# A change to a kernel

A Trainium2 kernel in raw Bass. Each change is traced through the code before it is run; then its result is given, and at the end why.

## The inputs

From the reference program:

~~~python
kernel_name = 'mk_conv_preact_d2_conv_nchw512_r2_f55387'
~~~

The reference program's inputs, by name, type and shape:

~~~text
x: float32 [16, 256, 32, 32]
L0_conv_conv_w: float32 [64, 256, 1, 1]
L0_conv_conv_b: float32 [64]
L0_conv_conv_k_w: float32 [1, 2, 1, 1]
L0_conv_conv_k_b: float32 [1]
L0_conv_conv_k2_w: float32 [1, 2, 1, 1]
L0_conv_conv_k2_b: float32 [1]
L0_conv_conv_kernel_w: float32 [25, 1, 1, 1]
L0_conv_conv_kernel_b: float32 [25]
L0_conv_conv_kernel2_w: float32 [9, 1, 1, 1]
L0_conv_conv_kernel2_b: float32 [9]
L0_conv_adap_bias: float32 [64]
L0_conv_atrous_bias: float32 [64]
L0_conv_fuse_w: float32 [256, 128, 1, 1]
L0_conv_fuse_b: float32 [256]
L1_conv_Wq: float32 [256, 256]
L1_conv_Wkv: float32 [512, 256]
L1_conv_Wout_w: float32 [256, 256]
L1_conv_Wout_b: float32 [256]
L1_conv_rel_h: float32 [31, 16]
L1_conv_rel_w: float32 [31, 16]
~~~

## The kernel

This version passes the check below.

~~~python
from contextlib import ExitStack
import numpy as np
import concourse.bass as bass
from concourse import mybir
F32 = mybir.dt.float32
BF16 = mybir.dt.bfloat16
ALU = mybir.AluOpType
ACT = mybir.ActivationFunctionType
AX = mybir.AxisListType
N, C, H, W = 16, 256, 32, 32
HW = H * W
HALF = HW // 2
NC2 = C // 128
CM = 64
GROUP = 8
EPS = 1e-5
BATCH = 4
BATCHES = N // BATCH
PAIRS = N // 2
PITCH = W + 2
PLANE = (H // 2 + 1) * PITCH
RING = 12
CG, NG = 8, 8
DX = 5
SLOTS = 2 * DX
KP = SLOTS * CG
PASSES = 3
KINDS = 4
TERMS = PASSES * KINDS
SPAN = (H // 2 + 2) * PITCH
RUN = SPAN - 2
GSET = 4 * SPAN
GRING, WRING = 3, 3
QUAD = 32
WSET = PASSES * 4 * QUAD
VALS = 2 * 4 * TERMS
WIN = 16
KEYS = WIN * WIN
IN0, IN1 = 8, 24
CHAINS = ((0, 1, 2, 3), (4, 5, 6, 7), (8, 9, 10, 11), (12, 13), (14,), (15,))
CHAIN_OF = {n: b for b, images in enumerate(CHAINS) for n in images}
EARLY = 3
LATE_AT = 3
BY_VECTOR = ((N - 2, 1), (N - 1, 1))
STATS = [4 * (n + 1) for n in range(N - 2)] + [4 * N - 6, 4 * N - 4]
CONST = 128 + 8 + 8
LOADC = 256 + 80 + 8
def build(nc, x, first, loads, fusion, tables, wkv, wout_t, out):
    with ExitStack() as ctx:
        def sb(name, shape, dt=F32):
            return ctx.enter_context(nc.sbuf_tensor(name, shape, dt))
        def pb(name, size):
            return ctx.enter_context(nc.psum_tensor(name, [128, size], F32))
        def sem(name):
            return ctx.enter_context(nc.semaphore(name))
        xs = sb("xs", [128, N * NC2 * HW])
        fc = sb("fc", [128, 2 + RING * PLANE + PITCH + 2])
        gs = sb("gs", [128, GRING * GSET])
        wd = sb("wd", [128, WRING * WSET])
        y = sb("y", [128, HW])
        cst = sb("cst", [128, CONST])
        used = [2 * GSET]
        def early(*shape):
            size = int(np.prod(shape))
            used[0] += size
            ap = gs[:, used[0] - size:used[0]]
            names = "abcde"[:len(shape)]
            return ap.rearrange(f"p ({' '.join(names)}) -> p {' '.join(names)}", **dict(zip(names, shape)))
        wv, wot, ldc, tm, gx = early(512), early(512), early(LOADC), early(5 * 2 * TERMS), early(NG * N)
        bst, sq = early(BATCH, NC2, 2, 6), early(BATCHES * 4)
        gmean, gneg, gvar, rstd, cenx = (early(BATCHES, BATCH, NC2) for _ in range(5))
        gm, gmr = early(NC2, N), early(BATCHES, NC2, BATCH)
        gmat, eye, sel, gmask = cst[:, 0:128], cst[0:KP, 128:136], ldc[0:CM, 256:336], ldc[0:CM, 336:344]
        cw = ldc[:, 0:256].rearrange("p (c m) -> p c m", c=NC2)
        cb, yb, fb, wb, own, other = (cst[:, a:b] for a, b in (
            (136, 137), (137, 138), (138, 140), (140, 142), (142, 143), (143, 144)))
        fw = sb("fw", [128, 2 * C])
        wk, bk, mix_a, mix_c, mix_d = (tm[0:KP, 2 * TERMS * i:2 * TERMS * (i + 1)] for i in range(5))
        awq = sb("awq", [128, 2 * TERMS])
        cwq = sb("cwq", [128, 2 * TERMS])
        dtq = sb("dtq", [128, 2 * TERMS])
        dall = sb("dall", [128, VALS])
        vals = sb("vals", [128, 2 * VALS])
        gr = sb("gr", [128, NG * N])
        gsum = sb("gsum", [128, NG])
        nwb1 = sb("nwb1", [128, NC2])
        nwb2 = sb("nwb2", [128, NC2])
        wbk = sb("wbk", [128, NC2])
        mv = sb("mv", [128, N, NC2, 2])
        fbias = sb("fbias", [128, N])
        acc = sb("acc", [128, N, NC2, 2])
        blk = sb("blk", [128, N * NC2, 3, 3])
        minus_half = sb("minus_half", [128, NC2 * BATCH])
        b6 = sb("b6", [128, 2, 2, 6])
        mvl = sb("mvl", [128, 2, 2])
        at = sb("at", [128, NC2 * C])
        chain = [sb(f"chain{b}", [128, 216]) for b in range(2)]
        def part(b, o, size):
            return chain[b % 2][:, o:o + size]
        cmean, cneg, cvar, crstd, cshift = ([part(b, 8 * i, 8) for b in range(2)] for i in range(5))
        wrow, wsum, cen, gnw, vec = ([part(b, o, n) for b in range(2)]
                                     for o, n in ((40, 48), (88, 32), (120, 32), (152, 32), (184, 32)))
        wlate = sb("wlate", [128, NC2 * BATCH * CM])
        wsc = [t.rearrange("p (c j m) -> p c j m", c=NC2, j=BATCH)
               for t in (y[:, 0:512], y[:, 512:1024], y[:, 0:512], wlate[:, :])]
        junkl = [wd[:, 512 * b:512 * (b + 1)].bitcast(BF16) for b in range(2)]
        junk = sb("junk", [128, HW], BF16)
        py = [pb(f"py{b}", HW) for b in range(2)]
        pf = pb("pf", NC2 * HW)
        s_const = sem("first_constants_loaded")
        s_fw = sem("fusion_weights_loaded")
        s_tm = sem("tap_tables_loaded")
        s_x = [sem(f"x_loaded{n}") for n in range(N + 1)]
        s_attw = sem("attention_weights_loaded")
        s_gs = [sem(f"shifted_copies_loaded{b}") for b in range(GRING)]
        s_dve = sem("dve_step")
        s_pool = sem("pool_step")
        s_half = sem("minus_half_ready")
        s_bias = sem("statistic_biases_ready")
        s_zero = sem("pads_zeroed")
        s_gin = sem("channel_stats_ready")
        s_xs = sem("x_sums_ready")
        s_gout = sem("group_stats_done")
        s_var = sem("variance_ready")
        s_rstd = sem("rstd_ready")
        s_gmr = sem("shift_ready")
        s_wsc = sem("scaled_weights_ready")
        s_pbias = sem("shift_product_done")
        s_fbias = sem("f_bias_ready")
        s_fmm = sem("f_products_done")
        s_fev = sem("f_stored")
        s_gm = sem("pixel_means_ready")
        s_ybias = sem("fusion_bias_product_done")
        s_fb = sem("fusion_bias_ready")
        s_gmm = sem("g_product_done")
        s_gx = sem("g_spread")
        s_rep = sem("g_copied_to_slots")
        s_gall = sem("g_and_d_ready")
        s_wd0 = sem("first_weights_ready")
        s_wd = sem("weights_ready")
        s_taps = sem("taps_done")
        s_ya = sem("first_half_stored")
        s_y = sem("y_ready")
        s_fuse = sem("fusion_done")
        s_res = sem("x1_part_ready")
        s_stat = sem("x1_statistic_done")
        s_statd = sem("x1_statistic_done_by_vector")
        s_blk = sem("block_sums_ready")
        s_atm = sem("attention_product_done")
        s_at = sem("attention_matrix_ready")
        s_grp = sem("x1_group_sums_done")
        s_cvar = sem("x1_variance_ready")
        s_gnw = sem("window_means_ready")
        s_att = sem("inner_vectors_done")
        s_vec = sem("inner_vectors_stored")
        s_inner = sem("inner_blocks_added")
        s_innerd = sem("inner_blocks_added_by_vector")
        s_store = sem("stored")
        def x1(n, c):
            return xs[:, (n * NC2 + c) * HW:(n * NC2 + c + 1) * HW]
        def image(ap):
            return ap.rearrange("p (r c) -> p r c", c=W)
        def channel_values(t):
            return t.rearrange("p (s j q o) -> p s j q o", s=2, j=PASSES, q=4)
        def table(t, s):
            return t[0:KP, TERMS * s:TERMS * (s + 1)].rearrange("p (j o) -> p j o", j=PASSES).unsqueeze(2).to_broadcast(
                [KP, PASSES, 4, KINDS])
        def per_group(ap):
            return ap.unsqueeze(1).unsqueeze(3).to_broadcast([KP, PASSES, 4, KINDS])
        def g_of(n, s):
            return per_group(gr[0:KP, 4 * N * s + n:4 * N * (s + 1):N])
        def diagonals(h, j0, j1):
            return wd[0:KP, h % WRING * WSET + 128 * j0:h % WRING * WSET + 128 * j1].rearrange("p (t m) -> p t m", m=CG)
        def spread(v, h, j0, j1):
            o = 4 * TERMS * (h % 2)
            return v[:, o + 16 * j0:o + 16 * j1].unsqueeze(2).to_broadcast([KP, 16 * (j1 - j0), CG])
        def eyes(j0, j1):
            return eye.unsqueeze(1).to_broadcast([KP, 16 * (j1 - j0), CG])
        def by_parity(ap):
            return ap.rearrange("p (a t w) -> p t a w", t=2, w=W)
        GSUMS, SHIFT, GPIX, GREP, YBIAS = 0, HALF, 3 * HALF, 3 * HALF + 32, 3 * HALF + 160
        def small(b):
            if b >= EARLY:
                return py[(b - EARLY) % 2][:, 0:HALF]
            return py[CHAINS[b][-1] % 2][:, 0:HALF]
        def products(b):
            if b >= EARLY:
                return py[(b - EARLY) % 2][:, HALF:HW]
            return py[(CHAINS[b][-1] + 1) % 2][:, 0:HALF]
        def quad(r):
            return slice(QUAD * r, QUAD * (r + 1))
        LO, HI = slice(0, 64), slice(64, 128)
        x_v = x.rearrange("n (c p) h w -> p (n c) (h w)", p=128)
        out_v = out.rearrange("n (c p) h w -> p (n c) (h w)", p=128)
        def add_inner(engine, n):
            b = CHAIN_OF[n]
            size = len(CHAINS[b])
            v = vec[b % 2][:, 0:8 * size].rearrange("p (c j w) -> p c j w", c=NC2, j=size)
            j = n - CHAINS[b][0]
            for c in range(NC2):
                img = image(x1(n, c))
                for k in range(2):
                    rows = img[:, IN0 + 8 * k:IN0 + 8 * k + 8, IN0:IN1].rearrange("p r (b c) -> p r b c", b=2)
                    vecs = v[:, c, j, 2 * k:2 * k + 2].unsqueeze(1).unsqueeze(3)
                    ins = engine.tensor_tensor(rows, rows, vecs.to_broadcast([128, 8, 2, 8]), ALU.add)
            return ins
        block = ctx.enter_context(nc.Block())
        @block.sync
        def _(sp):
            for n in range(N - 1):
                sp.dma_start(xs[:, n * NC2 * HW:(n + 1) * NC2 * HW].rearrange("p (c f) -> p c f", c=NC2),
                             x_v[:, n * NC2:(n + 1) * NC2, :]).then_inc(s_x[n], 16)
            for c in range(NC2):
                sp.dma_start(x1(N - 1, c), x_v[:, (N - 1) * NC2 + c, :]).then_inc(s_x[N - 1 + c], 16)
            sp.dma_start(wv.rearrange("p (k c) -> p k c", k=2),
                         wkv[C:2 * C, :].rearrange("(k p) c -> p k c", p=128)).then_inc(s_attw, 16)
            sp.dma_start(wot.rearrange("p (k o) -> p k o", k=2),
                         wout_t.rearrange("(k p) o -> p k o", p=128)).then_inc(s_attw, 16)
            sp.wait_ge(s_zero, 3)
            def copies(h):
                n, part_ = h // 2, h % 2
                sp.wait_ge(s_fev, n + 1)
                if h == 2:
                    sp.wait_ge(s_atm, 1)
                    sp.wait_ge(s_wsc, BATCHES)
                if h >= GRING:
                    sp.wait_ge(s_taps, h - GRING + 1)
                for q in range(4):
                    rows = fc[4 * part_ + q:128:NG, n % RING * PLANE:n % RING * PLANE + RUN]
                    step = rows.ap[0][0]
                    src = bass.AP(rows.tensor, rows.offset, [[step, 2 * CG], [1, DX], [1, RUN]])
                    o = h % GRING * GSET + q * SPAN
                    sp.dma_start(gs[0:KP, o:o + RUN], src).then_inc(s_gs[h % GRING], 16)
            def store_rows(n, r0, r1):
                src = xs[:, n * NC2 * HW:(n + 1) * NC2 * HW].rearrange("p (c f) -> p c f", c=NC2)
                sp.dma_start(out_v[:, n * NC2:(n + 1) * NC2, r0 * W:r1 * W],
                             src[:, :, r0 * W:r1 * W]).then_inc(s_store, 16)
            def outer(n):
                sp.wait_ge(s_res, 4 * n + 4)
                store_rows(n, 0, IN0)
                store_rows(n, IN1, H)
            def inner(n):
                if n < N - 2:
                    sp.wait_ge(s_inner, n + 1)
                else:
                    sp.wait_ge(s_innerd, n - (N - 3))
                store_rows(n, IN0, IN1)
            copies(0)
            copies(1)
            sp.dma_start(fw[:, :], fusion).then_inc(s_fw, 16)
            for n in range(1, N):
                copies(2 * n)
                copies(2 * n + 1)
                if n >= 3:
                    outer(n - 3)
                for b, images in enumerate(CHAINS):
                    if n - images[-1] in (5, 6):
                        for m in images[2 * (n - images[-1] - 5):][:2]:
                            inner(m)
            for n in range(N - 3, N):
                outer(n)
            for m in range(CHAINS[2][0], N):
                inner(m)
            sp.wait_ge(s_store, 16 * 3 * N)
        @block.gpsimd
        def _(pool):
            steps = [0]
            def link(ins):
                steps[0] += 1
                ins.then_inc(s_pool, 1)
                pool.wait_ge(s_pool, steps[0])
            pool.memset(minus_half[:, :], -0.5).then_inc(s_half, 1)
            pool.memset(fc[:, 0:2 + RING * PLANE].rearrange("p (r c) -> p r c", c=2)[:, 0::PITCH // 2, :],
                        0.0).then_inc(s_zero, 1)
            pool.memset(fc[:, 2:2 + RING * PLANE].rearrange("p (i f) -> p i f", i=RING)[:, :, 0:W], 0.0).then_inc(s_zero, 1)
            pool.memset(fc[:, 2 + RING * PLANE:], 0.0).then_inc(s_zero, 1)
            pool.wait_ge(s_half, 1)
            pool.wait_ge(s_const, 32)
            for k in range(BATCHES):
                pool.wait_ge(s_var, k + 1)
                pool.tensor_tensor(rstd[:, k].rearrange("p j c -> p (j c)"), gvar[:, k].rearrange("p j c -> p (j c)"),
                                   minus_half[:, :], ALU.pow).then_inc(s_rstd, 1)
                pool.wait_ge(s_rstd, k + 1)
                pool.tensor_tensor(gmr[:, k].rearrange("p c j -> p j c"), gmean[:, k], rstd[:, k],
                                   ALU.mult).then_inc(s_gmr, 1)
                if k == 2:
                    pool.wait_ge(s_fmm, BATCH)
                pool.tensor_tensor(wsc[k], cw[:, :, 0:CM].unsqueeze(2).to_broadcast([128, NC2, BATCH, CM]),
                                   rstd[:, k].rearrange("p j c -> p c j").unsqueeze(3).to_broadcast(
                                       [128, NC2, BATCH, CM]), ALU.mult).then_inc(s_wsc, 1)
            pool.wait_ge(s_gall, 1)
            def weights(n):
                if n == 2:
                    pool.wait_ge(s_wd0, 3)
                v = vals[0:KP, VALS * (n % 2):VALS * (n % 2 + 1)]
                for s in range(2):
                    ins = pool.tensor_tensor(channel_values(v)[:, s], table(awq, s), g_of(n, s), ALU.mult)
                link(ins)
                link(pool.tensor_tensor(v, v, dall[0:KP, :], ALU.add))
                link(pool.tensor_scalar(v, v, 0.0, None, ALU.max))
                for h in (2 * n, 2 * n + 1):
                    if h >= WRING:
                        pool.wait_ge(s_taps, h - WRING + 1)
                    pool.tensor_tensor(diagonals(h, 0, PASSES), spread(v, h, 0, PASSES), eyes(0, PASSES),
                                       ALU.mult).then_inc(s_wd, 1)
            def window_means(b):
                images = CHAINS[b]
                size = len(images)
                jc = NC2 * size
                blocks = blk[:, NC2 * images[0]:NC2 * (images[-1] + 1)]
                rows = wrow[b % 2][:, 0:6 * jc].rearrange("p (m a b) -> p m a b", a=2, b=3)
                sums = wsum[b % 2][:, 0:4 * jc].rearrange("p (m a b) -> p m a b", a=2, b=2)
                shift = cshift[b % 2][:, 0:jc]
                cens = cen[b % 2][:, 0:4 * jc]
                pool.wait_ge(s_cvar, b + 1)
                pool.tensor_tensor(crstd[b % 2][:, 0:jc], cvar[b % 2][:, 0:jc], minus_half[:, 0:jc], ALU.pow)
                pool.tensor_tensor(shift.rearrange("p (j c) -> p j c", c=NC2),
                                   cmean[b % 2][:, 0:jc].rearrange("p (j c) -> p j c", c=NC2),
                                   wbk[:, :].unsqueeze(1).to_broadcast([128, size, NC2]), ALU.add)
                pool.wait_ge(s_blk, images[-1] + 1)
                link(pool.tensor_tensor(rows, blocks[:, :, 0:2, :], blocks[:, :, 1:3, :], ALU.add))
                link(pool.tensor_tensor(sums, rows[:, :, :, 0:2], rows[:, :, :, 1:3], ALU.add))
                link(pool.tensor_tensor(cens.rearrange("p (m w) -> p m w", w=4),
                                        wsum[b % 2][:, 0:4 * jc].rearrange("p (m w) -> p m w", w=4),
                                        shift.unsqueeze(2).to_broadcast([128, jc, 4]), ALU.subtract))
                pool.tensor_tensor(gnw[b % 2][:, 0:4 * jc].rearrange("p (c j w) -> p j c w", c=NC2, j=size),
                                   cens.rearrange("p (j c w) -> p j c w", c=NC2, j=size),
                                   crstd[b % 2][:, 0:jc].rearrange("p (j c) -> p j c", c=NC2).unsqueeze(3).to_broadcast(
                                       [128, size, NC2, 4]), ALU.mult).then_inc(s_gnw, 1)
            def inner(n):
                pool.wait_ge(s_vec, CHAIN_OF[n] + 1)
                add_inner(pool, n).then_inc(s_inner, 1)
            weights(1)
            for p in range(1, N):
                if p + 1 < N:
                    weights(p + 1)
                for b, images in enumerate(CHAINS[:EARLY]):
                    if images[-1] + 3 == p:
                        window_means(b)
                    if p - images[-1] in (4, 5):
                        for n in images[2 * (p - images[-1] - 4):][:2]:
                            inner(n)
            inner(CHAINS[EARLY][0] - 2)
            window_means(EARLY)
            inner(CHAINS[EARLY][0] - 1)
            for n in CHAINS[EARLY]:
                inner(n)
            window_means(EARLY + 1)
            window_means(EARLY + 2)
        @block.scalar
        def _(act):
            act.dma_start(cst[:, :], first).then_inc(s_const, 16)
            act.dma_start(ldc, loads).then_inc(s_const, 16)
            act.dma_start(tm[0:KP], tables).then_inc(s_tm, 16)
            sums = [0]
            def x_sum(n, c):
                act.wait_ge(s_x[n + c] if n == N - 1 else s_x[n], 16)
                for e, (func, scale) in enumerate(((ACT.Copy, 1.0 / HW), (ACT.Square, HW ** -0.5))):
                    m = sums[0]
                    sums[0] += 1
                    if m >= 2:
                        act.wait_ge(s_xs, m - 1)
                    act.activation(junkl[m % 2], x1(n, c), func, scale=scale,
                                   accum_out=mv[:, n, c, e:e + 1]).then_inc(s_xs, 1)
            def f_bias(k):
                act.wait_ge(s_pbias, k + 1)
                act.activation(fbias[:, BATCH * k:BATCH * (k + 1)], pf[:, SHIFT + BATCH * k:SHIFT + BATCH * (k + 1)],
                               ACT.Identity, scale=-1.0, bias=cb).then_inc(s_fbias, 1)
            def store_f(k, j):
                n = BATCH * k + j
                src = (pf[:, 0:HW] if k == BATCHES - 1 else py[j // 2][:, :])[:, j % 2 * HALF:(j % 2 + 1) * HALF]
                act.wait_ge(s_fmm, n + 1)
                act.wait_ge(s_fbias, k + 1)
                o = 2 + n % RING * PLANE + PITCH
                dst = fc[:, o:o + PLANE - PITCH].rearrange("p (r c) -> p r c", c=PITCH)[:, :, 0:W]
                act.activation(dst, image(src), ACT.Relu, bias=fbias[:, n:n + 1]).then_inc(s_fev, 1)
            act.wait_ge(s_const, 32)
            act.wait_ge(s_zero, 3)
            for k in range(BATCHES):
                x_sum(BATCH * k + 1, 0)
                x_sum(BATCH * k + 1, 1)
                if k == BATCHES - 1:
                    x_sum(N - 1, 0)
                if k:
                    f_bias(k - 1)
                    for j in range(BATCH):
                        store_f(k - 1, j)
                if k < BATCHES - 1:
                    x_sum(BATCH * k + 3, 0)
            act.wait_ge(s_atm, 1)
            act.activation(at[:, :], pf[:, HW:HW + NC2 * C], ACT.Copy).then_inc(s_at, 1)
            f_bias(BATCHES - 1)
            def store_first(n):
                act.wait_ge(s_taps, 2 * n + 1)
                if n:
                    act.wait_ge(s_fuse, 4 * n)
                for t, mine in enumerate((own, other)):
                    act.activation(y[:, t * HALF:(t + 1) * HALF], py[n % 2][:, 0:HALF], ACT.Copy,
                                   scale=mine).then_inc(s_ya, 1)
            def late_f(first_):
                for h in range(2 * first_, 2 * first_ + 4):
                    act.wait_ge(s_gs[h % GRING], 64 * (h // GRING + 1))
                for j in range(first_, first_ + 2):
                    store_f(BATCHES - 1, j)
            stats = [0]
            def statistics(n, c):
                act.wait_ge(s_res, 4 * n + 2 * c + 2)
                for e, (func, scale, bias) in enumerate(((ACT.Identity, KEYS / HW, nwb1),
                                                         (ACT.Square, KEYS * HW ** -0.5, nwb2))):
                    m = stats[0]
                    stats[0] += 1
                    if m:
                        act.wait_ge(s_stat, m)
                    act.activation(junk[:, :], x1(n, c), func, scale=scale, bias=bias[:, c:c + 1],
                                   accum_out=acc[:, n, c, e:e + 1]).then_inc(s_stat, 1)
            act.wait_ge(s_bias, 1)
            for n in range(N):
                if n == LATE_AT + 1:
                    late_f(2)
                store_first(n)
                if n == 0:
                    late_f(0)
                if n >= 1:
                    for c in range(NC2):
                        if (n - 1, c) not in BY_VECTOR:
                            statistics(n - 1, c)
            statistics(N - 1, 0)
        @block.vector
        def _(dve):
            steps = [0]
            def link(ins):
                steps[0] += 1
                ins.then_inc(s_dve, 1)
                dve.wait_ge(s_dve, steps[0])
            def x_stats(n, cs):
                for c in cs:
                    dve.wait_ge(s_x[n + c] if n == N - 1 else s_x[n], 16)
                    for h in range(2):
                        ins = dve.bn_stats(bst[:, n % BATCH, c, h, :], x1(n, c)[:, h * HALF:(h + 1) * HALF])
                link(ins)
                for c in cs:
                    ins = dve.bn_aggr(mv[:, n, c, :], bst[:, n % BATCH, c, :, :].rearrange("p h s -> p (h s)"))
                link(ins)
            def squares(k):
                m = mv[:, BATCH * k:BATCH * k + 3:2, :, :]
                s = sq[:, 4 * k:4 * k + 4].rearrange("p (j c) -> p j c", c=NC2)
                link(dve.tensor_tensor(s, m[:, :, :, 0], m[:, :, :, 0], ALU.mult))
                dve.tensor_tensor(m[:, :, :, 1], m[:, :, :, 1], s, ALU.add)
            def last_square(k):
                m = mv[:, BATCH * k + 3, 1, :]
                dve.scalar_tensor_tensor(out=m[:, 1:2], in0=m[:, 0:1], scalar=m[:, 0:1], in1=m[:, 1:2],
                                         op0=ALU.mult, op1=ALU.add).then_inc(s_gin, 1)
            def variance(k):
                dve.wait_ge(s_gout, k + 1)
                out2 = pf[:, GSUMS + 16 * k:GSUMS + 16 * (k + 1)].rearrange("p (j c s) -> p j c s", j=BATCH, c=NC2)
                link(dve.tensor_copy(gmean[:, k], out2[:, :, :, 0]))
                link(dve.scalar_tensor_tensor(out=gneg[:, k], in0=gmean[:, k], scalar=-1.0, in1=gmean[:, k],
                                              op0=ALU.mult, op1=ALU.mult))
                dve.scalar_tensor_tensor(out=gvar[:, k], in0=out2[:, :, :, 1], scalar=EPS, in1=gneg[:, k],
                                         op0=ALU.add, op1=ALU.add).then_inc(s_var, 1)
                link(dve.tensor_tensor(cenx[:, k], mv[:, BATCH * k:BATCH * (k + 1), :, 0], gmean[:, k], ALU.subtract))
            def pixel_means(k):
                dve.wait_ge(s_rstd, k + 1)
                dve.tensor_tensor(gm[:, :, BATCH * k:BATCH * (k + 1)].rearrange("p c j -> p j c"), cenx[:, k],
                                  rstd[:, k], ALU.mult).then_inc(s_gm, 1)
            def constants():
                dve.wait_ge(s_tm, 16)
                dve.wait_ge(s_const, 32)
                dve.tensor_scalar(nwb1[:, :], wb, -1.0 * KEYS / HW, None, ALU.mult)
                dve.tensor_scalar(nwb2[:, :], wb, -1.0 * KEYS * HW ** -0.5, None, ALU.mult)
                dve.tensor_scalar(wbk[:, :], wb, float(KEYS), None, ALU.mult).then_inc(s_bias, 1)
                dt = dtq[0:KP, :]
                dve.tensor_tensor(awq[0:KP, :], wk, mix_a, ALU.mult)
                dve.scalar_tensor_tensor(out=cwq[0:KP, :], in0=wk, scalar=1.0 / N, in1=mix_c, op0=ALU.mult, op1=ALU.mult)
                link(dve.tensor_tensor(dt, mix_a, mix_c, ALU.add))
                link(dve.tensor_tensor(dt, dt, bk, ALU.mult))
                dve.tensor_tensor(dt, dt, mix_d, ALU.add)
                link(dve.tensor_tensor(fb, fb, wb, ALU.add))
            for k in range(BATCHES):
                x_stats(BATCH * k, (0, 1))
                if k:
                    variance(k - 1)
                x_stats(BATCH * k + 2, (0, 1))
                if k:
                    pixel_means(k - 1)
                squares(k)
                x_stats(BATCH * k + 3, (1,))
                last_square(k)
                if k == 0:
                    constants()
            variance(BATCHES - 1)
            pixel_means(BATCHES - 1)
            dve.wait_ge(s_gmm, 1)
            dve.scalar_tensor_tensor(out=gx[0:CM].rearrange("p (g n) -> p g n", g=NG),
                                     in0=pf[0:CM, GPIX:GPIX + N].unsqueeze(1).to_broadcast([CM, NG, N]),
                                     scalar=cb[0:CM, :], in1=gmask.unsqueeze(2).to_broadcast([CM, NG, N]),
                                     op0=ALU.add, op1=ALU.mult).then_inc(s_gx, 1)
            dve.wait_ge(s_rep, 1)
            link(dve.tensor_scalar(gr[0:KP, :], pf[0:KP, GREP:GREP + NG * N], 0.0, None, ALU.max))
            v0 = vals[0:KP, 0:VALS]
            da = dall[0:KP, :]
            vs, ds = channel_values(v0), channel_values(da)
            dve.tensor_tensor(vs[:, 0], table(awq, 0), g_of(0, 0), ALU.mult)
            link(dve.reduce_sum(gsum[0:KP, :], gr[0:KP, :].rearrange("p (g n) -> p g n", g=NG), AX.X))
            dve.tensor_tensor(vs[:, 1], table(awq, 1), g_of(0, 1), ALU.mult)
            for s in range(2):
                ins = dve.tensor_tensor(ds[:, s], table(cwq, s), per_group(gsum[0:KP, 4 * s:4 * s + 4]), ALU.mult)
            link(ins)
            for s in range(2):
                ins = dve.tensor_tensor(ds[:, s], ds[:, s], table(dtq, s), ALU.add)
            ins.then_inc(s_gall, 1)
            dve.wait_ge(s_gall, 1)
            link(dve.tensor_tensor(v0, v0, da, ALU.add))
            for h, j0, j1 in ((0, 0, 1), (0, 1, PASSES), (1, 0, PASSES)):
                dve.scalar_tensor_tensor(out=diagonals(h, j0, j1), in0=spread(v0, h, j0, j1), scalar=0.0,
                                         in1=eyes(j0, j1), op0=ALU.max, op1=ALU.mult).then_inc(s_wd0, 1)
            def residual(n):
                for c in range(NC2):
                    rows = by_parity(x1(n, c))
                    for t in range(2):
                        bank = 2 * c + t
                        dve.wait_ge(s_fuse, 4 * n + bank + 1)
                        dve.scalar_tensor_tensor(out=rows[:, t], in0=image(pf[:, bank * HALF:(bank + 1) * HALF]),
                                                 scalar=fb[:, c:c + 1], in1=rows[:, t], op0=ALU.add,
                                                 op1=ALU.add).then_inc(s_res, 1)
            def merge(n):
                dve.wait_ge(s_taps, 2 * n + 2)
                for t, mine in enumerate((other, own)):
                    half = y[:, t * HALF:(t + 1) * HALF]
                    dve.wait_ge(s_ya, 2 * n + t + 1)
                    dve.scalar_tensor_tensor(out=half, in0=py[n % 2][:, HALF:HW], scalar=mine, in1=half,
                                             op0=ALU.mult, op1=ALU.add).then_inc(s_y, 1)
            def block_sums(n, cs=(0, 1)):
                dve.wait_ge(s_res, 4 * n + 4)
                for c in cs:
                    v = image(x1(n, c))[:, 4:28, 4:28]
                    for a in range(3):
                        ins = dve.reduce_sum(blk[:, n * NC2 + c, a, :],
                                             v[:, 8 * a:8 * a + 8, :].rearrange("p r (b c) -> p b r c", b=3), AX.XY)
                if 1 in cs:
                    ins.then_inc(s_blk, 1)
            def statistics(n, c):
                k = BY_VECTOR.index((n, c))
                dve.wait_ge(s_res, 4 * n + 2 * c + 2)
                for h in range(2):
                    ins = dve.bn_stats(b6[:, k, h, :], x1(n, c)[:, h * HALF:(h + 1) * HALF])
                link(ins)
                link(dve.bn_aggr(mvl[:, k, :], b6[:, k, :, :].rearrange("p h s -> p (h s)")))
                a = acc[:, n, c, :]
                link(dve.tensor_scalar(a[:, 0:1], mvl[:, k, 0:1], float(KEYS), wbk[:, c:c + 1], ALU.mult, ALU.subtract))
                link(dve.tensor_scalar(mvl[:, k, 1:2], mvl[:, k, 1:2], float(KEYS * KEYS), None, ALU.mult))
                dve.scalar_tensor_tensor(out=a[:, 1:2], in0=a[:, 0:1], scalar=a[:, 0:1], in1=mvl[:, k, 1:2],
                                         op0=ALU.mult, op1=ALU.add).then_inc(s_statd, 1)
            def group_variance(b):
                jc = NC2 * len(CHAINS[b])
                sums = small(b)
                dve.wait_ge(s_grp, b + 1)
                if b >= 2:
                    dve.wait_ge(s_inner, CHAINS[b - 2][-1] + 1)
                link(dve.tensor_copy(cmean[b % 2][:, 0:jc], sums[:, 0:2 * jc:2]))
                link(dve.scalar_tensor_tensor(out=cneg[b % 2][:, 0:jc], in0=cmean[b % 2][:, 0:jc], scalar=-1.0,
                                              in1=cmean[b % 2][:, 0:jc], op0=ALU.mult, op1=ALU.mult))
                dve.scalar_tensor_tensor(out=cvar[b % 2][:, 0:jc], in0=sums[:, 1:2 * jc:2], scalar=EPS * KEYS * KEYS,
                                         in1=cneg[b % 2][:, 0:jc], op0=ALU.add, op1=ALU.add).then_inc(s_cvar, 1)
            def inner_vectors(b):
                size = 8 * len(CHAINS[b])
                dve.wait_ge(s_att, b + 1)
                dve.tensor_copy(vec[b % 2][:, 0:size], products(b)[:, 0:size]).then_inc(s_vec, 1)
            merge(0)
            dve.wait_ge(s_ybias, 1)
            dve.tensor_tensor(fb, pf[:, YBIAS:YBIAS + NC2], fb, ALU.add).then_inc(s_fb, 1)
            dve.wait_ge(s_fb, 1)
            for n in range(N):
                for b, images in enumerate(CHAINS[:EARLY]):
                    if images[-1] + 2 == n:
                        group_variance(b)
                    if images[-1] + 3 == n:
                        inner_vectors(b)
                if n == N - 1:
                    group_variance(EARLY)
                    statistics(N - 2, 1)
                residual(n)
                if n < N - 1:
                    merge(n + 1)
                    block_sums(n)
            inner_vectors(EARLY)
            statistics(N - 1, 1)
            group_variance(EARLY + 1)
            block_sums(N - 1, (0,))
            inner_vectors(EARLY + 1)
            block_sums(N - 1, (1,))
            group_variance(EARLY + 2)
            dve.wait_ge(s_vec, EARLY + 2)
            add_inner(dve, N - 2).then_inc(s_innerd, 1)
            inner_vectors(EARLY + 2)
            dve.wait_ge(s_vec, EARLY + 3)
            add_inner(dve, N - 1).then_inc(s_innerd, 1)
        @block.tensor
        def _(pe):
            pe.wait_ge(s_const, 32)
            def groups(k):
                pe.wait_ge(s_gin, k + 1)
                pe.wait_ge(s_xs, 6 * (k + 1))
                pe.matmul(pf[:, GSUMS + 16 * k:GSUMS + 16 * (k + 1)], gmat, mv[:, BATCH * k:BATCH * (k + 1)].rearrange("p j c s -> p (j c s)"),
                          start=True, stop=True).then_inc(s_gout, 1)
            def shifts(k):
                pe.wait_ge(s_gmr, k + 1)
                if k:
                    pe.wait_ge(s_fbias, k)
                for c in range(NC2):
                    mm = pe.matmul(pf[:, SHIFT + BATCH * k:SHIFT + BATCH * (k + 1)], cw[:, c, :], gmr[:, k, c, :],
                                   start=(c == 0), stop=(c == NC2 - 1))
                mm.then_inc(s_pbias, 1)
            def f_image(k, j, dst):
                pe.wait_ge(s_wsc, k + 1)
                for c in range(NC2):
                    for t, parts in enumerate((LO, HI)):
                        mm = pe.matmul(dst[parts, :], wsc[k][:, c, j, :], by_parity(x1(BATCH * k + j, c))[:, t],
                                       start=(c == 0), stop=(c == NC2 - 1))
                mm.then_inc(s_fmm, 1)
            def f_early(k, j):
                if k:
                    pe.wait_ge(s_fev, BATCH * (k - 1) + j + 1)
                f_image(k, j, py[j // 2][:, j % 2 * HALF:(j % 2 + 1) * HALF])
            def f_late(j):
                f_image(BATCHES - 1, j, pf[:, j % 2 * HALF:(j % 2 + 1) * HALF])
            def attention_matrix(c):
                for e in range(NC2):
                    mm = pe.matmul(pf[:, HW + C * c:HW + C * (c + 1)], wv[:, C * e + 128 * c:C * e + 128 * (c + 1)],
                                   wot[:, C * e:C * (e + 1)], start=(e == 0), stop=(e == NC2 - 1))
                return mm
            groups(0)
            shifts(0)
            for j in range(BATCH):
                f_early(0, j)
            groups(1)
            shifts(1)
            for j in range(BATCH):
                f_early(1, j)
            groups(2)
            shifts(2)
            f_early(2, 0)
            f_early(2, 1)
            groups(3)
            f_early(2, 2)
            f_early(2, 3)
            pe.wait_ge(s_gm, BATCHES)
            for c in range(NC2):
                mm = pe.matmul(pf[0:CM, GPIX:GPIX + N], cw[:, c, 0:CM], gm[:, c, :], start=(c == 0), stop=(c == NC2 - 1))
            mm.then_inc(s_gmm, 1)
            shifts(3)
            pe.wait_ge(s_gx, 1)
            pe.matmul(pf[0:KP, GREP:GREP + NG * N], sel, gx[0:CM], start=True, stop=True).then_inc(s_rep, 1)
            pe.wait_ge(s_attw, 32)
            attention_matrix(0)
            attention_matrix(1).then_inc(s_atm, 1)
            def round_(n, s, j):
                h = 2 * n + s
                for q in range(4):
                    w0 = h % WRING * WSET + (4 * j + q) * QUAD
                    g0 = h % GRING * GSET + q * SPAN + j * PITCH
                    rows = gs[0:KP, g0:g0 + (H // 2) * PITCH].rearrange("p (r c) -> p r c", c=PITCH)[:, :, 0:W]
                    mm = pe.matmul(py[n % 2][quad(q), s * HALF:(s + 1) * HALF], wd[0:KP, w0:w0 + QUAD], rows,
                                   start=(j == 0), stop=(j == PASSES - 1))
                return mm
            def taps(n, s):
                h = 2 * n + s
                pe.wait_ge(s_gs[h % GRING], 64 * (h // GRING + 1))
                if n:
                    pe.wait_ge(s_wd, h - 1)
                for j in range(PASSES):
                    if n == 0 and s == 0 and j < 2:
                        pe.wait_ge(s_wd0, j + 1)
                    if n == 0 and s == 1 and j == 0:
                        pe.wait_ge(s_wd0, 3)
                    mm = round_(n, s, j)
                mm.then_inc(s_taps, 1)
            def fuse(n):
                pe.wait_ge(s_y, 2 * n + 2)
                if n == 0:
                    pe.wait_ge(s_at, 1)
                    pe.wait_ge(s_fb, 1)
                    pe.wait_ge(s_fev, N - 2)
                if n == LATE_AT:
                    pe.wait_ge(s_fev, N)
                for c in range(NC2):
                    for t in range(2):
                        bank = 2 * c + t
                        if n:
                            pe.wait_ge(s_res, 4 * (n - 1) + bank + 1)
                        pe.matmul(pf[:, bank * HALF:(bank + 1) * HALF],
                                  fw[:, t * C + 128 * c:t * C + 128 * (c + 1)],
                                  y[:, t * HALF:(t + 1) * HALF], start=True, stop=True).then_inc(s_fuse, 1)
            def group_product(b):
                first_, size = CHAINS[b][0], len(CHAINS[b])
                pe.wait_ge(s_stat, STATS[CHAINS[b][-1]])
                pe.matmul(small(b)[:, 0:4 * size], gmat, acc[:, first_:first_ + size].rearrange("p j c s -> p (j c s)"),
                          start=True, stop=True).then_inc(s_grp, 1)
            def attention(b):
                size = 4 * len(CHAINS[b])
                pe.wait_ge(s_gnw, b + 1)
                for o in range(NC2):
                    for c in range(NC2):
                        mm = pe.matmul(products(b)[:, size * o:size * (o + 1)],
                                       at[:, C * c + 128 * o:C * c + 128 * (o + 1)],
                                       gnw[b % 2][:, size * c:size * (c + 1)], start=(c == 0), stop=(c == NC2 - 1))
                mm.then_inc(s_att, 1)
            for n in range(N):
                if n == 0:
                    pe.wait_ge(s_fev, 9)
                elif n == 1:
                    pe.wait_ge(s_fev, 11)
                else:
                    pe.wait_ge(s_ya, 2 * (n - 1))
                for b, images in enumerate(CHAINS[:EARLY]):
                    if images[-1] + 4 == n:
                        pe.wait_ge(s_cvar, b + 1)
                    if images[-1] + 5 == n:
                        pe.wait_ge(s_vec, b + 1)
                taps(n, 0)
                if n == 0:
                    pe.wait_ge(s_fw, 16)
                    for c in range(NC2):
                        mm = pe.matmul(pf[:, YBIAS + c:YBIAS + c + 1], fw[:, 128 * c:128 * (c + 1)], yb,
                                       start=True, stop=True)
                    mm.then_inc(s_ybias, 1)
                    f_late(0)
                    pe.wait_ge(s_fbias, BATCHES)
                    f_late(1)
                    pe.wait_ge(s_fev, 10)
                else:
                    for b, images in enumerate(CHAINS[:EARLY]):
                        if images[-1] + 3 == n:
                            pe.wait_ge(s_ya, 2 * n)
                            group_product(b)
                        if images[-1] + 4 == n:
                            pe.wait_ge(s_ya, 2 * n)
                            attention(b)
                    fuse(n - 1)
                if n == 1:
                    pe.wait_ge(s_fev, 12)
                elif n >= 2:
                    pe.wait_ge(s_y, 2 * (n - 1))
                taps(n, 1)
                if n == LATE_AT:
                    pe.wait_ge(s_res, 4 * (n - 1) + 2)
                    f_late(2)
                    f_late(3)
            pe.wait_ge(s_vec, EARLY)
            group_product(EARLY)
            fuse(N - 1)
            attention(EARLY)
            pe.wait_ge(s_statd, 1)
            group_product(EARLY + 1)
            attention(EARLY + 1)
            pe.wait_ge(s_statd, 2)
            group_product(EARLY + 2)
            attention(EARLY + 2)
def kernel(**inputs):
    import concourse.bacc as bacc
    from concourse.bass_utils import run_bass_kernel_spmd as run
    a = {k: np.ascontiguousarray(v) for k, v in inputs.items()}
    taps1, taps2 = a["L0_conv_conv_kernel_w"].reshape(-1), a["L0_conv_conv_kernel2_w"].reshape(-1)
    bias1, bias2 = a["L0_conv_conv_kernel_b"], a["L0_conv_conv_kernel2_b"]
    mix1 = np.concatenate([a["L0_conv_conv_k_w"].reshape(-1), a["L0_conv_conv_k_b"]])
    mix2 = np.concatenate([a["L0_conv_conv_k2_w"].reshape(-1), a["L0_conv_conv_k2_b"]])
    tables = np.zeros((2, CG, DX, 5, 2, PASSES, 2, 2), np.float32)
    for rho in range(2):
        for dx in range(-2, 3):
            for s in range(2):
                for j in range(PASSES):
                    for b in range(2):
                        dy = rho - 2 + 2 * j - (b ^ s)
                        for kind, (w, bias, mix) in enumerate(((taps1, bias1, mix1), (taps2, bias2, mix2))):
                            if abs(dy) > 2 or kind and (dy % 2 or dx % 2):
                                continue
                            t = (dy + 2) // 2 * 3 + (dx + 2) // 2 if kind else (dy + 2) * 5 + dx + 2
                            for i, v in enumerate((w[t], bias[t], *mix)):
                                tables[rho, :, dx + 2, i, s, j, b, kind] = v
    channel = np.arange(128)
    group_mean = (channel[:, None] // GROUP == channel[None, :] // GROUP).astype(np.float32) / GROUP
    slot_c = np.arange(KP) // DX % CG
    fmap = np.arange(CM)
    sel = np.zeros((128, KP), np.float32)
    sel[:CM] = fmap[:, None] // NG == slot_c[None, :]
    gmask = np.zeros((128, NG), np.float32)
    gmask[:CM] = fmap[:, None] % NG == np.arange(NG)[None, :]
    eye = np.zeros((128, CG), np.float32)
    eye[:KP] = slot_c[:, None] == np.arange(CG)[None, :]
    q, b, kind, c = np.unravel_index(channel, (4, 2, 2, CG))
    order = [CM * kind + NG * c + 4 * (b ^ t) + q for t in range(2)]
    masks = np.stack([b == 0, b == 1], 1).astype(np.float32)
    cw_t = a["L0_conv_conv_w"].reshape(CM, C).T.reshape(NC2, 128, CM).transpose(1, 0, 2)
    cw_2 = np.concatenate([cw_t, cw_t], 2).reshape(128, 256)
    fw_t = a["L0_conv_fuse_w"].reshape(C, 2 * CM).T
    conv_b = a["L0_conv_conv_b"].reshape(CM, 1)
    y_bias = np.concatenate([a["L0_conv_adap_bias"], a["L0_conv_atrous_bias"]])[order[0]].reshape(2 * CM, 1)
    fuse_b = a["L0_conv_fuse_b"].reshape(NC2, 128).T
    wout_b = a["L1_conv_Wout_b"].reshape(NC2, 128).T
    arrays = {
        "x": a["x"],
        "first": np.concatenate([group_mean, eye, np.concatenate([conv_b, conv_b], 0), y_bias, fuse_b,
                                 wout_b, masks], 1),
        "loads": np.concatenate([cw_2, sel, gmask], 1),
        "fusion": np.concatenate([fw_t[order[0]], fw_t[order[1]]], 1),
        "tables": tables.reshape(KP, 5 * 2 * TERMS),
        "wkv": a["L1_conv_Wkv"],
        "wout_t": a["L1_conv_Wout_w"].T,
    }
    arrays = {k + "_dram": np.ascontiguousarray(v) for k, v in arrays.items()}
    nc = bacc.Bacc("TRN2", target_bir_lowering=False, num_devices=1)
    args = [nc.dram_tensor(k, v.shape, mybir.dt.from_np(v.dtype), kind="ExternalInput").ap()
            for k, v in arrays.items()]
    out = nc.dram_tensor("out_dram", (N, C, H, W), F32, kind="ExternalOutput").ap()
    build(nc, *args, out)
    return run(nc, [arrays], core_ids=[0]).results[0]["out_dram"]
~~~

## The check

Each version is built for the chip and then run in the instruction-level simulator with its race detector on. The run must end, and the outputs must be finite and agree with the reference within bounds. A version can fail by a data race, a semaphore race, a deadlock, NaN or inf, wrong values, a read of memory that it has not written, or a refusal by the build. The simulator fills memory that was never written with NaN and refuses most reads of bytes that still belong to an earlier tile.

## Change 1, to the kernel above

~~~diff
--- before.py
+++ after.py
@@ -631,13 +631,17 @@
                 return mm
             groups(0)
             shifts(0)
-            for j in range(BATCH):
-                f_early(0, j)
+            f_early(0, 0)
+            f_early(0, 1)
+            f_early(0, 2)
             groups(1)
+            f_early(0, 3)
             shifts(1)
-            for j in range(BATCH):
-                f_early(1, j)
+            f_early(1, 0)
+            f_early(1, 1)
             groups(2)
+            f_early(1, 2)
+            f_early(1, 3)
             shifts(2)
             f_early(2, 0)
             f_early(2, 1)
~~~

### Trace

1. The single hunk alters the PE stream. `groups(1)` moves ahead of `f_early(0, 3)`, and `groups(2)` moves ahead of `f_early(1, 2)` and `f_early(1, 3)`. `shifts(1)` and `shifts(2)` still follow all four images of their previous batch. Touched are pf bank 0 (GSUMS), pf bank 1 (SHIFT), py[0] and py[1] with two banks each, and the semaphores s_gin, s_xs, s_gout, s_wsc, s_fev, s_fmm, s_gmr, s_fbias and s_pbias. No new name or shape appears.

2. Bank 0 first. `groups(1)` writes pf[:, 16:32], while `variance(0)` reads pf[:, 0:16] in the same bank. Can PE write while Vector reads? `f_early(0, 0)` precedes `groups(1)` and does `pe.wait_ge(s_wsc, k + 1)`, i.e. 1. Pool produces wsc[0] only after `pool.wait_ge(s_var, 1)`, and s_var rises on the last of the two PSUM-reading ops' chain in `variance(0)`; `gmean` was copied earlier behind a `link`. The later cenx op reads no PSUM. So `f_early(0, 0)` still closes this. For `groups(2)`, `f_early(1, 0)` waits for s_wsc >= 2, hence s_var >= 2: ordered.

3. Bank 1. `shifts(1)` waits `s_gmr >= 2` and `s_fbias >= 1`. The read by `f_bias(0)` of the bank is complete at s_fbias 1, so the write of pf[:, 516:520] is ordered.

4. py slots. `f_early(1, j)` waits `s_fev >= j + 1`, so each half is rewritten only after `store_f(0, j)` read it. `groups` does not touch py. The moved calls keep this.

5. Now the waits of `groups(1)`: `pe.wait_ge(s_gin, 2)` and `pe.wait_ge(s_xs, 6 * (k + 1))` = 12. Who raises s_xs to 12, and does that depend on anything PE issues later? Only `x_sum` on ScalarE increments s_xs, by two per call (Copy and Square).

6. ScalarE by hand. Trip k=0: `x_sum(1, 0)`, `x_sum(1, 1)`, `x_sum(3, 0)` bring s_xs to 6, so `groups(0)` passes. Trip k=1: `x_sum(5, 0)` and `x_sum(5, 1)` bring it to 10. Then comes `f_bias(0)`, waiting `s_pbias >= 1`, given by `shifts(0)`. Then `store_f(0, 0)` to `store_f(0, 3)` run, each waiting `s_fmm >= n + 1`, i.e. 1, 2, 3, 4. Only after these does `if k < BATCHES - 1: x_sum(BATCH * k + 3, 0)` issue `x_sum(7, 0)`, which takes s_xs to 11 and 12.

7. PE by hand in the new order. `groups(0)`, `shifts(0)`, then `f_early(0, 0)`, `(0, 1)`, `(0, 2)` leave s_fmm at 3, as `f_image` increments once per image and nothing else increments s_fmm. Next `groups(1)` holds PE at s_xs >= 12. ScalarE finishes `store_f(0, 2)` and stands at `act.wait_ge(s_fmm, 4)` in `store_f(0, 3)` with s_xs at 10. The fourth increment belongs to `f_early(0, 3)`, which stands behind `groups(1)` in the PE program. Each sequencer takes its instructions in program order, and the PE reorder window moves only LDWEIGHTS, not a matmul past a semaphore wait. The cycle is closed: PE waits for ScalarE, ScalarE waits for PE.

8. Could another source break it? Vector's `x_stats` raises only s_gin and s_dve; Pool raises neither s_xs nor s_fmm. The old order had `f_early(0, 3)` ahead, giving s_fmm 4 before the s_xs wait of 12, so the constants agree there.

9. `groups(2)` has the same shape: it needs s_xs >= 18, but before `store_f(1, 0..3)` in trip k=2 the count is 12 + 4 = 16, and `store_f(1, 2)` needs s_fmm >= 7 while only 6 precede. That is a second cycle, never reached. `groups(3)` is unmoved: trip k=3 runs `x_sum(13, 0)`, `x_sum(13, 1)`, `x_sum(15, 0)` before its stores, reaching 24 without the last images, so its place before `f_early(2, 2)` is sound.

10. Weighing: PSUM orderings in steps 2 to 4 hold, and all accesses before the stall are in the former order. The cycle at `groups(1)` against `store_f(0, 3)` depends on no timing and arises on every schedule. The forecast is a hang, with PE at s_xs 12 and ScalarE at s_fmm 4.

Verdict before the run: it deadlocks (chance of passing: 1 in 100).

### Result

The version deadlocked.

~~~text
DeadlockException: Deadlock detected!
simulate(): machine quiescent with 41 timeline(s) still parked — deadlock:
  core 0 I-1117: parked on SemWait { wait: SyncWait { sync_type: semaphore, id: 131, ant_name: Some("group_stats_done"), wait_mode: sem_ge_imm, wait_value: Some(2), wait_reg: None }, receive_overhead_ns: 7 }
  core 0 I-1650: parked on SemWait { wait: SyncWait { sync_type: semaphore, id: 130, ant_name: Some("x_sums_ready"), wait_mode: sem_ge_imm, wait_value: Some(12), wait_reg: None }, receive_overhead_ns: 29 }
  core 0 I-359: parked on SemWait { wait: SyncWait { sync_type: semaphore, id: 132, ant_name: Some("variance_ready"), wait_mode: sem_ge_imm, wait_value: Some(2), wait_reg: None }, receive_overhead_ns: 35 }
[cut]
~~~

## Trying a fix

Steps 6 and 7 found it: I-1650 is parked on x_sums_ready 12, and I-1117 and I-359 wait downstream for group_stats_done 2 and variance_ready 2. Raising s_xs before ScalarE's stores also cures step 9's s_xs 18 and keeps the moved calls.

~~~diff
--- before.py
+++ after.py
@@ -380,12 +380,9 @@
                 x_sum(BATCH * k + 1, 0)
                 x_sum(BATCH * k + 1, 1)
-                if k == BATCHES - 1:
-                    x_sum(N - 1, 0)
+                x_sum(BATCH * k + 3, 0)
                 if k:
                     f_bias(k - 1)
                     for j in range(BATCH):
                         store_f(k - 1, j)
-                if k < BATCHES - 1:
-                    x_sum(BATCH * k + 3, 0)
             act.wait_ge(s_atm, 1)
             act.activation(at[:, :], pf[:, HW:HW + NC2 * C], ACT.Copy).then_inc(s_at, 1)
~~~

Each trip now raises s_xs by six before its stores, giving 12 and 18 where groups(1) and groups(2) need them. The sums wait only for loads and earlier sums, and write disjoint mv columns. Trip 3 still sums image 15. The stores of batch 0 need s_fmm 4, which precedes groups(2). The main risk is an unlisted ordering of reused PSUM or semaphores, but the waits on s_wsc, s_fev and s_fbias still cover it. Chance of passing: 93 in 100.

The patched version passed the check.

The run confirms that both moved calls, `groups(1)` and `groups(2)`, get their sums; the patched version was not run on a chip. The patch cures the fault and keeps the whole change. It gives up an overlap: `f_bias(0)` and the batch 0 stores now stand behind `x_sum(7, 0)` and its load, and those of batch 1 behind `x_sum(11, 0)`. Placing these sums just before `store_f(0, 3)` and `store_f(1, 2)` would also do.

## Why change 1 failed

The deciding rule comes from the code: an engine's program holds later instructions behind an unmet wait, so a wait cannot be fed by work that stands behind another engine's wait for something that the blocked engine issues only later. Before the change, for batches 0 and 1, all of `f_early(k, j)` stood ahead of `groups(k + 1)`, so ScalarE's stores could finish and the sum behind them could run. A chip would hang too; the Trainium skill's "Debugging Trainium Hangs" lists unsatisfiable waits as a cause.

The trace in hindsight. The forecast of a hang was right, and steps 6 and 7 decided it; their counts hold. Step 8 is false in "Vector's `x_stats` raises only s_gin and s_dve": `x_stats` raises only `s_dve`, through `link`, and `last_square` raises `s_gin`. The conclusion stands, since neither touches `s_xs` or `s_fmm`.

Step 9's second cycle is real in the failing code but was never reached. The patched version lacks it, since `s_xs` reaches 18 before any store of batch 1. Its pass also bears out the PSUM orderings of steps 2 to 4, because it keeps the moved calls in the PE order that the trace examined.

To carry over. When a matmul group is moved earlier in the PE stream past products that another engine consumes, count the semaphore it waits for up to that engine's next wait on the products now left behind it.
